# First full kernel for the one-block vision tower: Scharr tokeniser, causal attention, routed expert layer and both layer norms, written in raw Bass with hand-placed semaphores

A Trainium2 kernel in raw Bass, reviewed for correctness before it was run.

## The reference

~~~python
import numpy as np
import jax
import jax.numpy as jnp
def _softmax(x, axis=-1):
    return jax.nn.softmax(x, axis=axis)
def _gelu(x):
    return jax.nn.gelu(x, approximate=True)
def _silu(x):
    return jax.nn.silu(x)
def _sigmoid(x):
    return jax.nn.sigmoid(x)
def _layernorm(x, axis=-1, eps=1e-05):
    m = jnp.mean(x, axis=axis, keepdims=True)
    v = jnp.var(x, axis=axis, keepdims=True)
    return (x - m) / jnp.sqrt(v + eps)
def _scatter_add(tgt, idx, src, axis=0):
    return tgt.at[idx].add(src)
def _segment_sum(src, seg, n):
    return jax.ops.segment_sum(src, seg, n)
kernel_name = 'mk_vit_tower_postln_d1_tok_img1024_r4_4dbc27'
def setup_inputs(seed: int=0):
    np.random.seed(seed)
    _w = jnp.asarray
    def _rec_inputs():
        import jax
        import jax.numpy as jnp
        _rk = jax.random.key(seed)
        x = jax.random.uniform(jax.random.fold_in(_rk, 1), (8, 3, 256, 256), jnp.float32, 0.0, 1)
        return x
    x = _rec_inputs()
    def _L0_tok_setup():
        import jax, jax.numpy as jnp
        import numpy as np
        _GRAY_W = (0.2989, 0.587, 0.114)
        key = jax.random.key(seed)
        x = jax.random.uniform(key, (32, 3, 256, 256), dtype=jnp.float32)
        sx = jnp.array([[-3.0, 0.0, 3.0], [-10.0, 0.0, 10.0], [-3.0, 0.0, 3.0]], dtype=jnp.float32)
        scharr = jnp.stack([sx, sx.T])[:, None, :, :]
        return {'x': x, 'scharr': scharr}
    _L0_tok_all = _L0_tok_setup()
    _L0_tok_in = {k: v for k, v in _L0_tok_all.items() if k in ('scharr',)}
    del _L0_tok_all
    def _L0_attn_setup():
        import jax, jax.numpy as jnp
        import numpy as np
        D = 256
        key = jax.random.key(seed)
        ks = jax.random.split(key, 7)
        s = 1.0 / np.sqrt(D)
        X = jax.random.normal(ks[0], (4, 512, D), dtype=jnp.float32)
        Wq = jax.random.uniform(ks[1], (D, D), jnp.float32, -s, s)
        Wk = jax.random.uniform(ks[2], (D, D), jnp.float32, -s, s)
        Wv = jax.random.uniform(ks[3], (D, D), jnp.float32, -s, s)
        bq = jax.random.uniform(ks[4], (D,), jnp.float32, -s, s)
        bk = jax.random.uniform(ks[5], (D,), jnp.float32, -s, s)
        bv = jax.random.uniform(ks[6], (D,), jnp.float32, -s, s)
        return {'X': X, 'Wq': Wq, 'bq': bq, 'Wk': Wk, 'bk': bk, 'Wv': Wv, 'bv': bv}
    _L0_attn_all = _L0_attn_setup()
    _L0_attn_in = {k: v for k, v in _L0_attn_all.items() if k in ('Wq', 'bq', 'Wk', 'bk', 'Wv', 'bv')}
    del _L0_attn_all
    def _L0_ffn_setup():
        import jax, jax.numpy as jnp
        import numpy as np
        N_EXPERTS = 8
        CAP_FACTOR = 1.25
        BATCH, SEQ, DMODEL, DFF = (4, 512, 256, 1024)
        key = jax.random.key(seed)
        k0, k1, k2, k3 = jax.random.split(key, 4)
        x = jax.random.normal(k0, (BATCH, SEQ, DMODEL), dtype=jnp.float32)
        Wr = jax.random.normal(k1, (DMODEL, N_EXPERTS), dtype=jnp.float32) * 0.02
        W1 = jax.random.normal(k2, (N_EXPERTS, DMODEL, DFF), dtype=jnp.float32) * 0.02
        W2 = jax.random.normal(k3, (N_EXPERTS, DFF, DMODEL), dtype=jnp.float32) * 0.02
        return {'x': x, 'Wr': Wr, 'W1': W1, 'W2': W2}
    _L0_ffn_all = _L0_ffn_setup()
    _L0_ffn_in = {k: v for k, v in _L0_ffn_all.items() if k in ('Wr', 'W1', 'W2')}
    del _L0_ffn_all
    return {'x': x, 'L0_tok_scharr': _L0_tok_in['scharr'], 'L0_attn_Wq': _L0_attn_in['Wq'], 'L0_attn_bq': _L0_attn_in['bq'], 'L0_attn_Wk': _L0_attn_in['Wk'], 'L0_attn_bk': _L0_attn_in['bk'], 'L0_attn_Wv': _L0_attn_in['Wv'], 'L0_attn_bv': _L0_attn_in['bv'], 'L0_ffn_Wr': _L0_ffn_in['Wr'], 'L0_ffn_W1': _L0_ffn_in['W1'], 'L0_ffn_W2': _L0_ffn_in['W2']}
def reference(x, L0_tok_scharr, L0_attn_Wq, L0_attn_bq, L0_attn_Wk, L0_attn_bk, L0_attn_Wv, L0_attn_bv, L0_ffn_Wr, L0_ffn_W1, L0_ffn_W2):
    import jax
    import jax.numpy as jnp
    def _L0_tok_ref(x, scharr):
        import jax, jax.numpy as jnp
        import numpy as np
        _GRAY_W = (0.2989, 0.587, 0.114)
        w = jnp.asarray(_GRAY_W, dtype=x.dtype)
        gray = jnp.einsum('bchw,c->bhw', x, w)[:, None]
        edges = jax.lax.conv_general_dilated(gray, scharr, window_strides=(1, 1), padding='SAME', dimension_numbers=('NCHW', 'OIHW', 'NCHW'))
        abs_edges = jnp.sqrt(jnp.square(edges))
        edge = abs_edges.sum(axis=1) / 2
        return edge
    def _L0_attn_ref(X, Wq, bq, Wk, bk, Wv, bv):
        import jax, jax.numpy as jnp
        import numpy as np
        D = 256
        N, S, Dm = X.shape
        scale = jnp.asarray(Dm ** 0.5, X.dtype)
        Q = jnp.einsum('nsd,ed->nse', X, Wq) + bq
        K = jnp.einsum('nsd,ed->nse', X, Wk) + bk
        V = jnp.einsum('nsd,ed->nse', X, Wv) + bv
        scores = jnp.einsum('nqd,nkd->nqk', Q, K) / scale
        causal = jnp.triu(jnp.ones((S, S), dtype=bool), k=1)
        scores = jnp.where(causal, -jnp.inf, scores)
        weights = jax.nn.softmax(scores, axis=-1)
        return jnp.einsum('nqk,nkd->nqd', weights, V)
    def _L0_ffn_ref(x, Wr, W1, W2):
        import jax, jax.numpy as jnp
        import numpy as np
        N_EXPERTS = 8
        CAP_FACTOR = 1.25
        BATCH, SEQ, DMODEL, DFF = (4, 512, 256, 1024)
        B, S, D = x.shape
        E = W1.shape[0]
        cap = int(CAP_FACTOR * B * S / E)
        t = x.reshape(-1, D)
        probs = jax.nn.softmax(t @ Wr, axis=-1)
        idx = jnp.argmax(probs, axis=-1)
        pmax = jnp.max(probs, axis=-1)
        onehot = jax.nn.one_hot(idx, E, dtype=jnp.int32)
        pos = jnp.sum(jnp.cumsum(onehot, axis=0) * onehot, axis=-1) - 1
        kept = pos < cap
        flat = idx * cap + jnp.minimum(pos, cap - 1)
        disp = jnp.zeros((E * cap, D), t.dtype).at[flat].add(t * kept[:, None].astype(t.dtype))
        ein = disp.reshape(E, cap, D)
        h = jax.nn.relu(jnp.einsum('ecd,edf->ecf', ein, W1))
        eout = jnp.einsum('ecf,efd->ecd', h, W2).reshape(E * cap, D)
        comb = jnp.where(kept[:, None], eout[flat], t)
        factor = jnp.where(kept, pmax, jnp.ones_like(pmax))
        out = (comb * factor[:, None]).reshape(B, S, D)
        return out
    h = _L0_tok_ref(x, L0_tok_scharr)
    h = _layernorm(h + _L0_attn_ref(h, L0_attn_Wq, L0_attn_bq, L0_attn_Wk, L0_attn_bk, L0_attn_Wv, L0_attn_bv), axis=-1)
    h = _layernorm(h + _L0_ffn_ref(h, L0_ffn_Wr, L0_ffn_W1, L0_ffn_W2), axis=-1)
    return h
_drawn_inputs = setup_inputs
def setup_inputs(seed=0):
    import zlib
    import numpy as np
    out = dict(_drawn_inputs(seed))
    spreads = {}
    factors = {'L0_attn_bq': 8.0,
     'L0_attn_bk': 8.0,
     'L0_attn_bv': 2.831,
     'L0_ffn_Wr': 2.828,
     'L0_ffn_W1': 3.063}
    for name, (base, spread) in spreads.items():
        noise = np.random.default_rng([zlib.crc32(name.encode()), seed]).standard_normal(out[name].shape)
        drawn = base * np.exp(spread * noise) if base else spread * noise
        out[name] = jnp.asarray(drawn.astype(out[name].dtype))
    for name, factor in factors.items():
        out[name] = (out[name] * factor).astype(out[name].dtype)
    return out
~~~

## The kernel

A first version; none has passed the check yet.

The kernel computes the whole tower in one launch, with the engines software-pipelined over the eight pictures and then over the eight experts. The Scharr filter runs as banded matmuls over a padded gray image, and attention folds Wq and Wk into one matrix so that scores need a single projection. Routing finds each token's running position by matmuls with triangular and all-ones matrices. Kept rows are scattered into a DRAM table of capacity slots and dropped rows go straight to the output. Each expert then reads its 320 slots, runs two matmuls, normalises, and scatters rows back by the token id carried in the row.

~~~python
from contextlib import ExitStack
import concourse.bass as bass
from concourse import mybir
P = 128
ALU = mybir.AluOpType
ACT = mybir.ActivationFunctionType
AX_X = mybir.AxisListType.X
F32 = mybir.dt.float32
BF16 = mybir.dt.bfloat16
U32 = mybir.dt.uint32
GRAY = (0.2989, 0.587, 0.114)
EPS = 1e-5
MASKED = -3.0e38
CAP_FACTOR = 1.25
NOWHERE = 1 << 20
def vit_tower_kernel(
    nc: bass.Bass,
    x: bass.AP,
    scharr: bass.AP,
    Wq: bass.AP,
    bq: bass.AP,
    Wk: bass.AP,
    bk: bass.AP,
    Wv: bass.AP,
    bv: bass.AP,
    Wr: bass.AP,
    W1: bass.AP,
    W2: bass.AP,
    out: bass.AP,
):
    B, CH, S, D = x.shape
    E, _, F = W1.shape
    DC, SC, FC = D // P, S // P, F // P
    T = B * S
    CAP = int(CAP_FACTOR * T / E)
    TAPS = 3
    BW = P + 4
    BN = P + 2
    ROW = D + 2
    SLOTS = [(i, min(P, CAP - i)) for i in range(0, CAP, P)]
    NS = len(SLOTS)
    SCALE = float(D) ** -0.5
    assert D == 2 * P and S == 2 * P and CH == 3 and F % P == 0
    dispatched = nc.dram_tensor("dispatched", [E * CAP, ROW], F32, kind="Internal").ap()
    out_rows = out.rearrange("b s d -> (b s) d")
    with ExitStack() as ctx:
        def sb(name, shape, dt=F32):
            return ctx.enter_context(nc.sbuf_tensor(name, shape, dt))
        def sem(name):
            return ctx.enter_context(nc.semaphore(name))
        bank = [ctx.enter_context(nc.psum_tensor(f"bank{i}", [P, 512], F32)) for i in range(8)]
        ident = sb("ident", [P, P])
        causal = sb("causal", [P, S])
        tri = sb("tri", [P, P], BF16)
        ones = sb("ones", [P, P], BF16)
        tap_mask = sb("tap_mask", [P, TAPS, BW])
        taps = sb("taps", [P, 2 * TAPS * TAPS])
        half_taps = sb("half_taps", [P, 2 * TAPS * TAPS])
        band = sb("band", [P, TAPS, 2, BW])
        rank = sb("rank", [P, SC, E])
        token_id = sb("token_id", [P, T // P], U32)
        token_idf = sb("token_idf", [P, T // P])
        minus_half = sb("minus_half", [P, 4])
        blank = sb("blank", [P, ROW])
        wq = sb("wq", [P, DC, D])
        wk = sb("wk", [P, DC, D])
        wv = sb("wv", [P, DC, D])
        wvT = sb("wvT", [P, DC, D])
        wqk = sb("wqk", [P, DC, D])
        bqc = sb("bqc", [P, DC])
        bkc = sb("bkc", [P, DC])
        bvb = sb("bvb", [P, D])
        wr = sb("wr", [P, DC, E])
        key_bias = sb("key_bias", [P, DC])
        row_bias = sb("row_bias", [P, DC])
        bias_dot = sb("bias_dot", [P, 1])
        NW = 3
        w1 = sb("w1", [P, NW, DC, F])
        w2 = sb("w2", [P, NW, FC, D])
        pix = sb("pix", [P, 2, CH, SC, D])
        red = sb("red", [P, 2, SC, D])
        gray = sb("gray", [P, 2, SC, D + 2])
        edges_abs = sb("edges_abs", [P, DC, 2, S])
        xT = sb("xT", [P, 2, DC, S])
        xb = sb("xb", [P, 2, SC, D])
        yT = sb("yT", [P, DC, S])
        val = sb("val", [P, 2, SC, D])
        score = sb("score", [P, SC, S])
        rmax = sb("rmax", [P, 2, SC])
        rowc = sb("rowc", [P, SC])
        rowcs = sb("rowcs", [P, SC])
        mrow = sb("mrow", [P, SC])
        nbias = sb("nbias", [P, SC])
        prob = sb("prob", [P, SC, S])
        psumr = sb("psumr", [P, 2, SC])
        rinv = sb("rinv", [P, 2, SC])
        probT = sb("probT", [P, S + P])
        resid = sb("resid", [P, 2, SC, D])
        stats = sb("stats", [P, SC, 6])
        mv = sb("mv", [P, SC, 2])
        ve = sb("ve", [P, SC])
        rstd = sb("rstd", [P, SC])
        nmr = sb("nmr", [P, SC])
        trow = sb("trow", [P, 2, SC, ROW])
        tT = sb("tT", [P, DC, S])
        stats2 = sb("stats2", [P, SC, 6])
        mv2 = sb("mv2", [P, SC, 2])
        ve2 = sb("ve2", [P, SC])
        rstd2 = sb("rstd2", [P, SC])
        sc2 = sb("sc2", [P, SC])
        nmr2 = sb("nmr2", [P, SC])
        lone = sb("lone", [P, 2, SC, D])
        lmax = sb("lmax", [P, SC])
        hit = sb("hit", [P, SC, E])
        hrank = sb("hrank", [P, SC, E])
        best = sb("best", [P, SC])
        onehot = sb("onehot", [P, SC, E], BF16)
        onehots = sb("onehots", [P, B + 1, E], BF16)
        lsub = sb("lsub", [P, SC, E])
        lexp = sb("lexp", [P, SC, E])
        lsum = sb("lsum", [P, SC])
        mine = sb("mine", [P, SC, E])
        place = sb("place", [P, SC])
        over = sb("over", [P, SC])
        base = sb("base", [P, SC])
        slot = sb("slot", [P, 2, SC], U32)
        alone = sb("alone", [P, 2, SC], U32)
        keptn = sb("keptn", [P, SC])
        ein = sb("ein", [P, 2, NS, ROW])
        einT = sb("einT", [P, 2, DC, CAP])
        hT = sb("hT", [P, 3, CAP])
        y = sb("y", [P, 2, NS, D])
        ystats = sb("ystats", [P, NS, 6])
        ymv = sb("ymv", [P, NS, 2])
        yve = sb("yve", [P, NS])
        yrstd = sb("yrstd", [P, NS])
        ynmr = sb("ynmr", [P, NS])
        z = sb("z", [P, 2, NS, D])
        consts_in = sem("consts_in")
        attn_w_in = sem("attn_w_in")
        w_in = [sem(f"w_in{i}") for i in range(NW)]
        pix_in = [sem(f"pix_in{i}") for i in range(2)]
        blanked = sem("blanked")
        rows_out = [sem(f"rows_out{i}") for i in range(2)]
        lone_out = [sem(f"lone_out{i}") for i in range(2)]
        ein_in = [sem(f"ein_in{i}") for i in range(2)]
        z_out = [sem(f"z_out{i}") for i in range(2)]
        pool_const = sem("pool_const")
        pool_step = sem("pool_step")
        dve_step = sem("dve_step")
        dve_const = sem("dve_const")
        band_ready = sem("band_ready")
        setup_mm = sem("setup_mm")
        setup_ev = sem("setup_ev")
        red_ready = sem("red_ready")
        gray_ready = sem("gray_ready")
        conv_done = sem("conv_done")
        edges_ready = sem("edges_ready")
        xT_ready = sem("xT_ready")
        xnat_done = sem("xnat_done")
        y_done = sem("y_done")
        v_done = sem("v_done")
        xb_ready = sem("xb_ready")
        yT_ready = sem("yT_ready")
        val_ready = sem("val_ready")
        scores_done = sem("scores_done")
        nbias_ready = sem("nbias_ready")
        probs_ready = sem("probs_ready")
        pT_done = sem("pT_done")
        probT_ready = sem("probT_ready")
        attn_done = sem("attn_done")
        resid_ready = sem("resid_ready")
        var_ready = sem("var_ready")
        t_ready = sem("t_ready")
        tT_done = sem("tT_done")
        tT_ready = sem("tT_ready")
        logits_done = sem("logits_done")
        lsub_ready = sem("lsub_ready")
        lexp_ready = sem("lexp_ready")
        onehot_ready = sem("onehot_ready")
        count_done = sem("count_done")
        slot_ready = sem("slot_ready")
        factor_ready = sem("factor_ready")
        var2_ready = sem("var2_ready")
        einT_done = sem("einT_done")
        einT_ready = sem("einT_ready")
        h_done = sem("h_done")
        h_ready = sem("h_ready")
        h_used = sem("h_used")
        lone_ready = sem("lone_ready")
        y_ready = sem("y_ready")
        yvar_ready = sem("yvar_ready")
        z_ready = sem("z_ready")
        block = ctx.enter_context(nc.Block())
        N_SMALL = 6
        dispatched_w = dispatched.rearrange("(k p) r -> p k r", p=P)
        @block.sync
        def _(sp):
            def load_pictures(b):
                if b >= 2:
                    sp.wait_ge(gray_ready, b - 1)
                sp.dma_start(pix[:, b % 2].rearrange("p c s d -> p (c s) d"),
                             x[b].rearrange("c (s p) d -> p (c s) d", p=P)).then_inc(pix_in[b % 2], 16)
            load_pictures(0)
            sp.dma_start(taps[:, :], scharr.rearrange("f o a b -> o (f a b)").broadcast_to([P, 2 * TAPS * TAPS])
                         ).then_inc(consts_in, 16)
            sp.dma_start(wq[:, :, :], Wq.rearrange("(p c) d -> p c d", c=DC)).then_inc(attn_w_in, 16)
            sp.dma_start(wk[:, :, :], Wk.rearrange("(p c) d -> p c d", c=DC)).then_inc(attn_w_in, 16)
            sp.dma_start(wv[:, :, :], Wv.rearrange("(c p) d -> p c d", p=P)).then_inc(attn_w_in, 16)
            sp.dma_start(bqc[:, :], bq.rearrange("(p c) -> p c", c=DC)).then_inc(consts_in, 16)
            sp.dma_start(bkc[:, :], bk.rearrange("(p c) -> p c", c=DC)).then_inc(consts_in, 16)
            sp.dma_start(bvb[:, :], bv.rearrange("(o d) -> o d", o=1).broadcast_to([P, D])).then_inc(consts_in, 16)
            sp.dma_start(wr[:, :, :], Wr.rearrange("(c p) e -> p c e", p=P)).then_inc(consts_in, 16)
            load_pictures(1)
            sp.wait_ge(pool_const, 1)
            for k in range(E * CAP // P):
                sp.dma_start(dispatched_w[:, k, :], blank[:, :]).then_inc(blanked, 16)
            def load_expert(e):
                if e >= NW:
                    sp.wait_ge(h_used, FC * (e - NW + 1))
                sp.dma_start(w1[:, e % NW], W1[e].rearrange("(c p) f -> p c f", p=P)).then_inc(w_in[e % NW], 16)
                sp.dma_start(w2[:, e % NW], W2[e].rearrange("(c p) d -> p c d", p=P)).then_inc(w_in[e % NW], 16)
            for b in range(2, B):
                load_pictures(b)
                if b < 2 + NW:
                    load_expert(b - 2)
            def load_rows(e):
                if e >= 2:
                    sp.wait_ge(einT_done, e - 1)
                    sp.wait_ge(y_ready, e - 1)
                    sp.wait_ge(z_out[e % 2], 16 * NS * (e // 2))
                full = CAP // P
                sp.dma_start(ein[:, e % 2, 0:full, :],
                             dispatched[e * CAP:e * CAP + full * P].rearrange("(j p) r -> p j r", p=P)
                             ).then_inc(ein_in[e % 2], 16)
                sp.dma_start(ein[0:CAP - full * P, e % 2, full, :],
                             dispatched[e * CAP + full * P:(e + 1) * CAP]).then_inc(ein_in[e % 2], 16)
            for i in range(2):
                sp.wait_ge(rows_out[i], 16 * SC * (B // 2))
            load_rows(0)
            load_rows(1)
            for e in range(NW, E):
                load_expert(e)
                load_rows(e - 1)
            load_rows(E - 1)
            for i in range(2):
                sp.wait_ge(lone_out[i], 16 * SC * (B // 2))
                sp.wait_ge(z_out[i], 16 * NS * (E // 2))
        @block.gpsimd
        def _(pool):
            steps = [0]
            def link(ins):
                steps[0] += 1
                ins.then_inc(pool_step, 1)
                pool.wait_ge(pool_step, steps[0])
            link(pool.memset(blank[:, :], 0.0))
            pool.memset(blank[:, D + 1:D + 2].bitcast(U32), NOWHERE).then_inc(pool_const, 1)
            link(pool.memset(tap_mask[:, :, :], 0.0))
            link(pool.affine_select(out=tap_mask[:, :, :], in_=tap_mask[:, :, :], compare_op=ALU.not_equal,
                                    fill=1.0, base=-3, pattern=[[1, TAPS], [1, BW]], channel_multiplier=-1))
            pool.memset(gray[:, :, :, :], 0.0).then_inc(pool_const, 1)
            link(pool.memset(ident[:, :], 0.0))
            pool.affine_select(out=ident[:, :], in_=ident[:, :], compare_op=ALU.not_equal, fill=1.0,
                               base=0, pattern=[[-1, P]], channel_multiplier=1).then_inc(pool_const, 1)
            link(pool.memset(causal[:, :], 0.0))
            link(pool.affine_select(out=causal[:, S - P:S], in_=causal[:, S - P:S], compare_op=ALU.is_ge,
                                    fill=MASKED, base=0, pattern=[[-1, P]], channel_multiplier=1))
            link(pool.memset(tri[:, :], 1.0))
            link(pool.affine_select(out=tri[:, :], in_=tri[:, :], compare_op=ALU.is_ge, fill=0.0,
                                    base=0, pattern=[[1, P]], channel_multiplier=-1))
            link(pool.memset(ones[:, :], 1.0))
            link(pool.memset(onehots[:, 0, :], 0.0))
            link(pool.memset(ymv[:, :, :], 1.0))
            link(pool.memset(minus_half[:, :], -0.5))
            link(pool.iota(rank[:, :, :], pattern=[[0, SC], [-1, E]], base=E, channel_multiplier=0,
                           allow_small_or_imprecise_dtypes=True))
            link(pool.iota(token_id[:, :], pattern=[[P, T // P]], base=0, channel_multiplier=1))
            pool.iota(token_idf[:, :], pattern=[[P, T // P]], base=0, channel_multiplier=1,
                      allow_small_or_imprecise_dtypes=True).then_inc(pool_const, 1)
            def norm_rows(b):
                pool.wait_ge(var_ready, b + 1)
                link(pool.tensor_tensor(rstd[:, :], ve[:, :], minus_half[:, 0:SC], ALU.pow))
                link(pool.tensor_tensor(nmr[:, :], mv[:, :, 0], rstd[:, :], ALU.mult))
                link(pool.tensor_scalar(nmr[:, :], nmr[:, :], -1.0, 0.0, ALU.mult, ALU.add))
                if b >= 2:
                    pool.wait_ge(rows_out[b % 2], 16 * SC * (b // 2))
                    pool.wait_ge(tT_done, b - 1)
                link(pool.tensor_copy(trow[:, b % 2, :, D + 1:D + 2].bitcast(U32),
                                      token_id[:, SC * b:SC * b + SC].unsqueeze(2)))
                for s in range(SC):
                    pool.tensor_scalar(trow[:, b % 2, s, 0:D], resid[:, b % 2, s, :], rstd[:, s:s + 1],
                                       nmr[:, s:s + 1], ALU.mult, ALU.add).then_inc(t_ready, 1)
                pool.wait_ge(t_ready, SC * (b + 1))
            def norm_lone(b):
                pool.wait_ge(var2_ready, b + 1)
                link(pool.tensor_tensor(rstd2[:, :], ve2[:, :], minus_half[:, 0:SC], ALU.pow))
                link(pool.tensor_scalar(sc2[:, :], rstd2[:, :], 2.0, 0.0, ALU.mult, ALU.add))
                link(pool.tensor_tensor(nmr2[:, :], mv2[:, :, 0], sc2[:, :], ALU.mult))
                link(pool.tensor_scalar(nmr2[:, :], nmr2[:, :], -1.0, 0.0, ALU.mult, ALU.add))
                if b >= 2:
                    pool.wait_ge(lone_out[b % 2], 16 * SC * (b // 2))
                for s in range(SC):
                    pool.tensor_scalar(lone[:, b % 2, s, :], trow[:, b % 2, s, 0:D], sc2[:, s:s + 1],
                                       nmr2[:, s:s + 1], ALU.mult, ALU.add).then_inc(lone_ready, 1)
                pool.wait_ge(lone_ready, SC * (b + 1))
            def scatter(b):
                pool.wait_ge(slot_ready, b + 1)
                pool.wait_ge(factor_ready, b + 1)
                if b == 0:
                    pool.wait_ge(blanked, 16 * (E * CAP // P))
                for s in range(SC):
                    pool.indirect_dma_start(
                        dispatched, bass.IndirectOffsetOnAxis(ap=slot[:, b % 2, s:s + 1], axis=0),
                        trow[:, b % 2, s, :], None, bounds_check=E * CAP - 1, oob_is_err=False
                    ).then_inc(rows_out[b % 2], 16)
                for s in range(SC):
                    pool.indirect_dma_start(
                        out_rows, bass.IndirectOffsetOnAxis(ap=alone[:, b % 2, s:s + 1], axis=0),
                        lone[:, b % 2, s, :], None, bounds_check=T - 1, oob_is_err=False
                    ).then_inc(lone_out[b % 2], 16)
            for i in range(B + 2):
                if 1 <= i <= B:
                    norm_rows(i - 1)
                    norm_lone(i - 1)
                if 2 <= i:
                    scatter(i - 2)
            def norm_out(e):
                pool.wait_ge(yvar_ready, e + 1)
                link(pool.tensor_tensor(yrstd[:, :], yve[:, :], minus_half[:, 0:NS], ALU.pow))
                link(pool.tensor_tensor(ynmr[:, :], ymv[:, :, 0], yrstd[:, :], ALU.mult))
                link(pool.tensor_scalar(ynmr[:, :], ynmr[:, :], -1.0, 0.0, ALU.mult, ALU.add))
                if e >= 2:
                    pool.wait_ge(z_out[e % 2], 16 * NS * (e // 2))
                for j, (_, n) in enumerate(SLOTS):
                    pool.tensor_scalar(z[0:n, e % 2, j, :], y[0:n, e % 2, j, :], yrstd[0:n, j:j + 1],
                                       ynmr[0:n, j:j + 1], ALU.mult, ALU.add).then_inc(z_ready, 1)
                pool.wait_ge(z_ready, NS * (e + 1))
                for j, (_, n) in enumerate(SLOTS):
                    pool.indirect_dma_start(
                        out_rows,
                        bass.IndirectOffsetOnAxis(ap=ein[0:n, e % 2, j, D + 1:D + 2].bitcast(U32), axis=0),
                        z[0:n, e % 2, j, :], None, bounds_check=T - 1, oob_is_err=False
                    ).then_inc(z_out[e % 2], 16)
            for e in range(E):
                norm_out(e)
        @block.scalar
        def _(act):
            steps = [0]
            def scale_red(b):
                act.wait_ge(pix_in[b % 2], 16 * (b // 2 + 1))
                if b >= 2:
                    act.wait_ge(gray_ready, b - 1)
                act.activation(red[:, b % 2], pix[:, b % 2, 0], ACT.Copy, scale=GRAY[0]).then_inc(red_ready, 1)
            def edges(b):
                if b >= 1:
                    act.wait_ge(xT_ready, b)
                for c in range(DC):
                    act.wait_ge(conv_done, DC * b + c + 1)
                    act.activation(edges_abs[:, c].rearrange("p f s -> p (f s)"), bank[c][:, :], ACT.Abs
                                   ).then_inc(edges_ready, 1)
            def project(b):
                act.wait_ge(y_done, b + 1)
                if b >= 1:
                    act.wait_ge(scores_done, b)
                for c in range(DC):
                    ins = act.activation(yT[:, c, :], bank[3][:, c * S:(c + 1) * S], ACT.Identity,
                                         bias=key_bias[:, c:c + 1])
                ins.then_inc(yT_ready, 1)
                act.wait_ge(v_done, b + 1)
                if b >= 2:
                    act.wait_ge(attn_done, b - 1)
                act.activation(val[:, b % 2].rearrange("p s d -> p (s d)"), bank[4][:, :], ACT.Copy
                               ).then_inc(val_ready, 1)
            def probs(b):
                act.wait_ge(nbias_ready, b + 1)
                if b >= 1:
                    act.wait_ge(pT_done, b)
                if b >= 2:
                    act.wait_ge(resid_ready, b - 1)
                for s in range(SC):
                    n = (s + 1) * P
                    ins = act.activation(prob[:, s, 0:n], score[:, s, 0:n], ACT.Exp, bias=nbias[:, s:s + 1],
                                         scale=SCALE, accum_out=psumr[:, b % 2, s:s + 1])
                ins.then_inc(probs_ready, 1)
            def prob_t(b):
                act.wait_ge(pT_done, b + 1)
                if b >= 1:
                    act.wait_ge(attn_done, b)
                act.activation(probT[:, :], bank[7][:, 0:S + P], ACT.Copy).then_inc(probT_ready, 1)
            def t_t(b):
                act.wait_ge(tT_done, b + 1)
                if b >= 1:
                    act.wait_ge(logits_done, b)
                act.activation(tT[:, :, :].rearrange("p c s -> p (c s)"), bank[2][:, :], ACT.Copy
                               ).then_inc(tT_ready, 1)
            def route_exp(b):
                act.wait_ge(lsub_ready, b + 1)
                act.activation(lexp[:, :, :], lsub[:, :, :], ACT.Exp).then_inc(lexp_ready, 1)
            scale_red(0)
            scale_red(1)
            act.wait_ge(setup_mm, 1)
            for c in range(DC):
                ins = act.activation(wvT[:, c, :], bank[2][:, c * D:(c + 1) * D], ACT.Copy)
            ins.then_inc(setup_ev, 1)
            edges(0)
            act.wait_ge(setup_ev, 3)
            for i in range(B + 1):
                if i >= 1:
                    prob_t(i - 1)
                if i < B:
                    project(i)
                    if i + 2 < B:
                        scale_red(i + 2)
                    probs(i)
                    if i + 1 < B:
                        edges(i + 1)
                if i >= 1:
                    t_t(i - 1)
                    route_exp(i - 1)
            def ein_t(e):
                act.wait_ge(einT_done, e + 1)
                if e >= 2:
                    act.wait_ge(h_done, FC * (e - 1))
                for c, bk_ in enumerate((3, 7)):
                    ins = act.activation(einT[:, e % 2, c, :], bank[bk_][:, 0:CAP], ACT.Copy)
                ins.then_inc(einT_ready, 1)
            def hidden(e, j):
                n = FC * e + j
                act.wait_ge(h_done, n + 1)
                if n >= 3:
                    act.wait_ge(h_used, n - 2)
                act.activation(hT[:, n % 3, :], bank[n % 3][:, 0:CAP], ACT.Relu).then_inc(h_ready, 1)
            ein_t(0)
            for e in range(E):
                for j in range(FC):
                    hidden(e, j)
                    if j == 5 and e + 1 < E:
                        ein_t(e + 1)
        @block.vector
        def _(dve):
            steps = [0]
            def link(ins):
                steps[0] += 1
                ins.then_inc(dve_step, 1)
                dve.wait_ge(dve_step, steps[0])
            dve.wait_ge(consts_in, 16 * 5)
            dve.wait_ge(pool_const, 2)
            link(dve.tensor_scalar(half_taps[:, :], taps[:, :], 0.5, None, ALU.mult))
            for f in range(2):
                for dx in range(TAPS):
                    for dy in range(TAPS):
                        k = (f * TAPS + dy) * TAPS + dx
                        if dy == 0:
                            link(dve.tensor_scalar(band[:, dx, f, :], tap_mask[:, dy, :], half_taps[:, k:k + 1],
                                                   None, ALU.mult))
                        else:
                            ins = dve.scalar_tensor_tensor(band[:, dx, f, :], tap_mask[:, dy, :],
                                                           half_taps[:, k:k + 1], band[:, dx, f, :],
                                                           ALU.mult, ALU.add)
                            if dy < TAPS - 1:
                                link(ins)
                    ins.then_inc(band_ready, 1)
            def make_gray(b):
                dve.wait_ge(red_ready, b + 1)
                if b >= 2:
                    dve.wait_ge(conv_done, DC * (b - 1))
                g = gray[:, b % 2, :, 1:D + 1]
                link(dve.scalar_tensor_tensor(red[:, b % 2], pix[:, b % 2, 1], GRAY[1], red[:, b % 2],
                                              ALU.mult, ALU.add))
                dve.scalar_tensor_tensor(g, pix[:, b % 2, 2], GRAY[2], red[:, b % 2],
                                         ALU.mult, ALU.add).then_inc(gray_ready, 1)
            def tokens(b):
                if b >= 2:
                    dve.wait_ge(scores_done, b - 1)
                dve.wait_ge(edges_ready, DC * (b + 1))
                ins = dve.tensor_tensor(xT[:, b % 2], edges_abs[:, :, 0, :], edges_abs[:, :, 1, :], ALU.add)
                ins.then_inc(xT_ready, 1)
            def residual_in(b):
                dve.wait_ge(xnat_done, b + 1)
                for s in range(SC):
                    ins = dve.tensor_tensor(xb[:, b % 2, s, :], bank[2][:, s * D:(s + 1) * D], bvb[:, :], ALU.add)
                ins.then_inc(xb_ready, 1)
            def softmax_max(b):
                dve.wait_ge(scores_done, b + 1)
                if b >= 1:
                    dve.wait_ge(probs_ready, b)
                link(dve.tensor_scalar(rowc[:, :], bank[7][:, S + P:S + P + SC], bias_dot[:, 0:1], None, ALU.add))
                for s in range(SC):
                    n = (s + 1) * P
                    link(dve.tensor_tensor_reduce(score[:, s, 0:n], bank[6][:, s * S:s * S + n],
                                                  causal[:, S - n:S], 1.0, MASKED, ALU.add, ALU.max,
                                                  rmax[:, b % 2, s:s + 1]))
                link(dve.tensor_tensor(mrow[:, :], rmax[:, b % 2, :], rowc[:, :], ALU.add))
                link(dve.tensor_tensor(mrow[:, :], rowc[:, :], mrow[:, :], ALU.subtract))
                dve.tensor_scalar(nbias[:, :], mrow[:, :], SCALE, None, ALU.mult).then_inc(nbias_ready, 1)
            def softmax_sum(b):
                dve.wait_ge(probs_ready, b + 1)
                link(dve.reciprocal(rinv[:, b % 2, :], psumr[:, b % 2, :]))
            def attend(b):
                dve.wait_ge(attn_done, b + 1)
                if b >= 2:
                    dve.wait_ge(t_ready, SC * (b - 1))
                for s in range(SC):
                    ins = dve.scalar_tensor_tensor(resid[:, b % 2, s, :], bank[5][:, s * D:(s + 1) * D],
                                                   rinv[:, b % 2, s:s + 1], xb[:, b % 2, s, :], ALU.mult, ALU.add)
                    if s < SC - 1:
                        link(ins)
                link2(ins)
                for s in range(SC):
                    link(dve.bn_stats(stats[:, s, :], resid[:, b % 2, s, :]))
                if b >= 1:
                    dve.wait_ge(t_ready, SC * b)
                for s in range(SC):
                    link(dve.bn_aggr(mv[:, s, :], stats[:, s, :]))
                dve.tensor_scalar(ve[:, :], mv[:, :, 1], EPS, None, ALU.add).then_inc(var_ready, 1)
            resids = [0]
            def link2(ins):
                resids[0] += 1
                ins.then_inc(resid_ready, 1)
                dve.wait_ge(resid_ready, resids[0])
            def lone_stats(b):
                dve.wait_ge(t_ready, SC * (b + 1))
                if b >= 1:
                    dve.wait_ge(lone_ready, SC * b)
                for s in range(SC):
                    link(dve.bn_stats(stats2[:, s, :], trow[:, b % 2, s, 0:D]))
                for s in range(SC):
                    link(dve.bn_aggr(mv2[:, s, :], stats2[:, s, :]))
                dve.tensor_scalar(ve2[:, :], mv2[:, :, 1], 4.0, EPS, ALU.mult, ALU.add).then_inc(var2_ready, 1)
            def route(b):
                dve.wait_ge(logits_done, b + 1)
                logits = bank[5][:, 0:SC * E].rearrange("p (s e) -> p s e", e=E)
                link(dve.tensor_reduce(lmax[:, :], logits, AX_X, ALU.max))
                peak = lmax[:, :].unsqueeze(2).broadcast_to([P, SC, E])
                dve.tensor_tensor(lsub[:, :, :], logits, peak, ALU.subtract).then_inc(lsub_ready, 1)
                link(dve.tensor_tensor(hit[:, :, :], logits, peak, ALU.is_equal))
                link(dve.tensor_tensor(hrank[:, :, :], hit[:, :, :], rank[:, :, :], ALU.mult))
                link(dve.tensor_reduce(best[:, :], hrank[:, :, :], AX_X, ALU.max))
                link(dve.tensor_tensor(onehot[:, :, :], rank[:, :, :],
                                       best[:, :].unsqueeze(2).broadcast_to([P, SC, E]), ALU.is_equal))
                link(dve.tensor_tensor(onehots[:, b + 1, :], onehots[:, b, :], onehot[:, 0, :], ALU.add))
                dve.tensor_tensor(onehots[:, b + 1, :], onehots[:, b + 1, :], onehot[:, 1, :], ALU.add
                                  ).then_inc(onehot_ready, 1)
                dve.wait_ge(lexp_ready, b + 1)
                link(dve.tensor_reduce(lsum[:, :], lexp[:, :, :], AX_X, ALU.add))
                dve.reciprocal(trow[:, b % 2, :, D], lsum[:, :]).then_inc(factor_ready, 1)
            def assign(b):
                dve.wait_ge(count_done, b + 1)
                count = bank[5][:, SC * E:2 * SC * E].rearrange("p (s e) -> p s e", e=E)
                link(dve.tensor_tensor(mine[:, :, :], onehot[:, :, :], count, ALU.mult))
                link(dve.tensor_reduce(place[:, :], mine[:, :, :], AX_X, ALU.add))
                link(dve.tensor_scalar(base[:, :], best[:, :], -float(CAP), float(E * CAP - 1), ALU.mult, ALU.add))
                link(dve.tensor_scalar(over[:, :], place[:, :], float(CAP), float(NOWHERE), ALU.is_gt, ALU.mult))
                link(dve.tensor_tensor(base[:, :], base[:, :], place[:, :], ALU.add))
                if b >= 2:
                    dve.wait_ge(rows_out[b % 2], 16 * SC * (b // 2))
                    dve.wait_ge(lone_out[b % 2], 16 * SC * (b // 2))
                link(dve.tensor_tensor(slot[:, b % 2, :], base[:, :], over[:, :], ALU.add))
                link(dve.tensor_scalar(keptn[:, :], over[:, :], -1.0, float(NOWHERE), ALU.mult, ALU.add))
                dve.tensor_tensor(alone[:, b % 2, :], keptn[:, :], token_idf[:, SC * b:SC * b + SC], ALU.add
                                  ).then_inc(slot_ready, 1)
            make_gray(0)
            make_gray(1)
            dve.wait_ge(setup_mm, 2)
            for c in range(DC):
                ins = dve.tensor_copy(wqk[:, c, :], bank[3][:, c * D:(c + 1) * D])
            ins.then_inc(setup_ev, 1)
            link(dve.tensor_copy(key_bias[:, :], bank[4][:, 0:DC]))
            link(dve.tensor_copy(row_bias[:, :], bank[4][:, DC:2 * DC]))
            dve.tensor_copy(bias_dot[:, :], bank[4][:, 2 * DC:2 * DC + 1]).then_inc(setup_ev, 1)
            dve.wait_ge(pool_const, 4)
            tokens(0)
            for i in range(B + 2):
                if i >= 2:
                    assign(i - 2)
                if i < B:
                    residual_in(i)
                if 1 <= i <= B:
                    attend(i - 1)
                if i < B:
                    softmax_max(i)
                    if i + 2 < B:
                        make_gray(i + 2)
                    softmax_sum(i)
                    if i + 1 < B:
                        tokens(i + 1)
                if 1 <= i <= B:
                    lone_stats(i - 1)
                    route(i - 1)
            def expert_out(e):
                dve.wait_ge(h_used, FC * (e + 1))
                if e >= 2:
                    dve.wait_ge(z_ready, NS * (e - 1))
                for j, (_, n) in enumerate(SLOTS):
                    ins = dve.scalar_tensor_tensor(y[0:n, e % 2, j, :], bank[4 + j][0:n, 0:D],
                                                   ein[0:n, e % 2, j, D:D + 1], ein[0:n, e % 2, j, 0:D],
                                                   ALU.mult, ALU.add)
                    if j < NS - 1:
                        link(ins)
                ins.then_inc(y_ready, 1)
                dve.wait_ge(y_ready, e + 1)
                for j, (_, n) in enumerate(SLOTS):
                    link(dve.bn_stats(ystats[0:n, j, :], y[0:n, e % 2, j, :]))
                if e >= 1:
                    dve.wait_ge(z_ready, NS * e)
                for j, (_, n) in enumerate(SLOTS):
                    link(dve.bn_aggr(ymv[0:n, j, :], ystats[0:n, j, :]))
                dve.tensor_scalar(yve[:, :], ymv[:, :, 1], EPS, None, ALU.add).then_inc(yvar_ready, 1)
            for e in range(E):
                expert_out(e)
        @block.tensor
        def _(pe):
            def setup():
                pe.wait_ge(attn_w_in, 16 * 3)
                pe.wait_ge(pool_const, 3)
                for c in range(DC):
                    for k in range(DC):
                        ins = pe.transpose(bank[2][:, c * D + k * P:c * D + (k + 1) * P],
                                           wv[:, k, c * P:(c + 1) * P], ident[:, :])
                ins.then_inc(setup_mm, 1)
                pe.wait_ge(consts_in, 16 * 5)
                for c in range(DC):
                    for k in range(DC):
                        pe.matmul(bank[3][:, c * D:(c + 1) * D], wq[:, k, c * P:(c + 1) * P], wk[:, k, :],
                                  start=(k == 0), stop=(k == DC - 1))
                for c in range(DC):
                    for k in range(DC):
                        pe.matmul(bank[4][:, c:c + 1], wk[:, k, c * P:(c + 1) * P], bqc[:, k:k + 1],
                                  start=(k == 0), stop=(k == DC - 1))
                for c in range(DC):
                    for k in range(DC):
                        pe.matmul(bank[4][:, DC + c:DC + c + 1], wq[:, k, c * P:(c + 1) * P], bkc[:, k:k + 1],
                                  start=(k == 0), stop=(k == DC - 1))
                for k in range(DC):
                    ins = pe.matmul(bank[4][:, 2 * DC:2 * DC + 1], bqc[:, k:k + 1].broadcast_to([P, P]),
                                    bkc[:, k:k + 1], start=(k == 0), stop=(k == DC - 1))
                ins.then_inc(setup_mm, 1)
            def convolve(b):
                pe.wait_ge(gray_ready, b + 1)
                for c in range(DC):
                    if b >= 1:
                        pe.wait_ge(edges_ready, DC * (b - 1) + c + 1)
                    acc = bank[c][:, :].rearrange("p (f s) -> p f s", f=2)
                    for k in range(SC):
                        to = acc[:, :, 0:BN] if k == 0 else acc[:, :, S - BN:S]
                        src = slice(2, 2 + BN) if k == 0 else slice(0, BN)
                        for dx in range(TAPS):
                            ins = pe.matmul(to, gray[:, b % 2, k, c * P + dx:c * P + dx + P],
                                            band[:, dx, :, src], start=(k == 0 and dx == 0),
                                            stop=(k == SC - 1 and dx == TAPS - 1), skip_group_check=True)
                    ins.then_inc(conv_done, 1)
            def project(b):
                pe.wait_ge(xT_ready, b + 1)
                if b >= 1:
                    pe.wait_ge(tT_ready, b - 1) if b >= 2 else None
                for s in range(SC):
                    for c in range(DC):
                        ins = pe.transpose(bank[2][:, s * D + c * P:s * D + (c + 1) * P],
                                           xT[:, b % 2, c, s * P:(s + 1) * P], ident[:, :])
                ins.then_inc(xnat_done, 1)
                if b >= 1:
                    pe.wait_ge(yT_ready, b)
                for c in range(DC):
                    for k in range(DC):
                        ins = pe.matmul(bank[3][:, c * S:(c + 1) * S], wqk[:, k, c * P:(c + 1) * P],
                                        xT[:, b % 2, k, :], start=(k == 0), stop=(k == DC - 1))
                ins.then_inc(y_done, 1)
                if b >= 1:
                    pe.wait_ge(val_ready, b)
                for s in range(SC):
                    for k in range(DC):
                        ins = pe.matmul(bank[4][:, s * D:(s + 1) * D], xT[:, b % 2, k, s * P:(s + 1) * P],
                                        wvT[:, k, :], start=(k == 0), stop=(k == DC - 1))
                ins.then_inc(v_done, 1)
            def scores(b):
                pe.wait_ge(yT_ready, b + 1)
                if b >= 1:
                    pe.wait_ge(nbias_ready, b)
                    pe.wait_ge(probT_ready, b)
                for s in range(SC):
                    for k in range(DC):
                        pe.matmul(bank[7][:, S + P + s:S + P + s + 1], xT[:, b % 2, k, s * P:(s + 1) * P],
                                  row_bias[:, k:k + 1], start=(k == 0), stop=(k == DC - 1))
                for s in range(SC):
                    n = (s + 1) * P
                    for k in range(DC):
                        ins = pe.matmul(bank[6][:, s * S:s * S + n], yT[:, k, s * P:(s + 1) * P],
                                        xT[:, b % 2, k, 0:n], start=(k == 0), stop=(k == DC - 1))
                ins.then_inc(scores_done, 1)
            def prob_t(b):
                pe.wait_ge(probs_ready, b + 1)
                pe.transpose(bank[7][:, 0:P], prob[:, 0, 0:P], ident[:, :])
                pe.transpose(bank[7][:, P:2 * P], prob[:, 1, 0:P], ident[:, :])
                pe.transpose(bank[7][:, 2 * P:3 * P], prob[:, 1, P:2 * P], ident[:, :]).then_inc(pT_done, 1)
            def attend(b):
                pe.wait_ge(probT_ready, b + 1)
                pe.wait_ge(val_ready, b + 1)
                if b >= 1:
                    pe.wait_ge(slot_ready, b)
                pe.matmul(bank[5][:, 0:D], probT[:, 0:P], val[:, b % 2, 0, :], start=True, stop=True)
                pe.matmul(bank[5][:, D:2 * D], probT[:, P:2 * P], val[:, b % 2, 0, :], start=True, stop=False)
                pe.matmul(bank[5][:, D:2 * D], probT[:, 2 * P:3 * P], val[:, b % 2, 1, :], start=False, stop=True
                          ).then_inc(attn_done, 1)
            def turn(b):
                pe.wait_ge(t_ready, SC * (b + 1))
                pe.wait_ge(xb_ready, min(b + 2, B))
                for c in range(DC):
                    for s in range(SC):
                        ins = pe.transpose(bank[2][:, c * S + s * P:c * S + (s + 1) * P],
                                           trow[:, b % 2, s, c * P:(c + 1) * P], ident[:, :])
                ins.then_inc(tT_done, 1)
                pe.wait_ge(tT_ready, b + 1)
                for s in range(SC):
                    for k in range(DC):
                        ins = pe.matmul(bank[5][:, s * E:(s + 1) * E], tT[:, k, s * P:(s + 1) * P], wr[:, k, :],
                                        start=(k == 0), stop=(k == DC - 1))
                ins.then_inc(logits_done, 1)
            def count(b):
                pe.wait_ge(onehot_ready, b + 1)
                o = SC * E
                pe.matmul(bank[5][:, o:o + E], ones[:, :], onehots[:, b, :], start=True, stop=False)
                pe.matmul(bank[5][:, o:o + E], tri[:, :], onehot[:, 0, :], start=False, stop=True)
                pe.matmul(bank[5][:, o + E:o + 2 * E], ones[:, :], onehots[:, b, :], start=True, stop=False)
                pe.matmul(bank[5][:, o + E:o + 2 * E], ones[:, :], onehot[:, 0, :], start=False, stop=False)
                pe.matmul(bank[5][:, o + E:o + 2 * E], tri[:, :], onehot[:, 1, :], start=False, stop=True
                          ).then_inc(count_done, 1)
            setup()
            pe.wait_ge(band_ready, 2 * TAPS)
            convolve(0)
            pe.wait_ge(setup_ev, 3)
            for i in range(B + 2):
                if 1 <= i <= B:
                    prob_t(i - 1)
                if i >= 2:
                    count(i - 2)
                if i < B:
                    project(i)
                if 1 <= i <= B:
                    attend(i - 1)
                if i < B:
                    scores(i)
                    if i + 1 < B:
                        convolve(i + 1)
                if 1 <= i <= B:
                    turn(i - 1)
            def ein_t(e):
                pe.wait_ge(ein_in[e % 2], 32 * (e // 2 + 1))
                if e >= 1:
                    pe.wait_ge(einT_ready, e)
                for c, bk_ in enumerate((3, 7)):
                    for j, (o, n) in enumerate(SLOTS):
                        ins = pe.transpose(bank[bk_][:, o:o + n], ein[0:n, e % 2, j, c * P:(c + 1) * P],
                                           ident[0:n, 0:n])
                ins.then_inc(einT_done, 1)
            def hidden(e, j):
                n = FC * e + j
                if j == 0:
                    pe.wait_ge(w_in[e % NW], 32 * (e // NW + 1))
                    pe.wait_ge(einT_ready, e + 1)
                if n >= 3:
                    pe.wait_ge(h_ready, n - 2)
                for k in range(DC):
                    ins = pe.matmul(bank[n % 3][:, 0:CAP], w1[:, e % NW, k, j * P:(j + 1) * P],
                                    einT[:, e % 2, k, :], start=(k == 0), stop=(k == DC - 1))
                ins.then_inc(h_done, 1)
            def expert_out(e, j):
                n = FC * e + j
                pe.wait_ge(h_ready, n + 1)
                if j == 0 and e >= 1:
                    pe.wait_ge(y_ready, e)
                for i, (o, w) in enumerate(SLOTS):
                    ins = pe.matmul(bank[4 + i][0:w, 0:D], hT[:, n % 3, o:o + w], w2[:, e % NW, j, :],
                                    start=(j == 0), stop=(j == FC - 1))
                ins.then_inc(h_used, 1)
            ein_t(0)
            for e in range(E):
                for j in range(FC):
                    hidden(e, j)
                    if j == 5 and e + 1 < E:
                        ein_t(e + 1)
                    if j >= 2:
                        expert_out(e, j - 2)
                for j in range(FC - 2, FC):
                    expert_out(e, j)
_INS = ['x', 'L0_tok_scharr', 'L0_attn_Wq', 'L0_attn_bq', 'L0_attn_Wk', 'L0_attn_bk', 'L0_attn_Wv', 'L0_attn_bv',
        'L0_ffn_Wr', 'L0_ffn_W1', 'L0_ffn_W2']
_OUTS = [((8, 256, 256), 'float32')]
def kernel(**inputs):
    import numpy as _np
    import concourse.bacc as _bacc
    from concourse import mybir as _mybir
    from concourse.bass_utils import run_bass_kernel_spmd as _run
    nc = _bacc.Bacc("TRN2", target_bir_lowering=False, num_devices=1)
    arrays, args = {}, []
    for name in _INS:
        a = _np.ascontiguousarray(inputs[name])
        arrays[f"in_{name}_dram"] = a
        args.append(nc.dram_tensor(f"in_{name}_dram", a.shape, _mybir.dt.from_np(a.dtype), kind="ExternalInput").ap())
    for i, (shape, dtype) in enumerate(_OUTS):
        dt = _mybir.dt.from_np(_np.dtype(dtype))
        args.append(nc.dram_tensor(f"out_{i}_dram", shape, dt, kind="ExternalOutput").ap())
    vit_tower_kernel(nc, *args)
    r = _run(nc, [arrays], core_ids=[0])
    got = tuple(r.results[0][f"out_{i}_dram"] for i in range(len(_OUTS)))
    return got[0]
~~~

## The check

The check is the build for the chip, then a run in the instruction-level simulator with its race detector on. The run must end, and the outputs must be finite and agree with the reference within bounds. The ways it can end:

A. it passes
B. a data race: two accesses to the same memory (SBUF, PSUM or DRAM) that nothing orders, a PSUM bank conflict among them
C. a semaphore race: a wait that different increments can meet, or an increment or clear that is not ordered with a wait and can change what the wait sees
D. deadlock or hang: instructions wait on each other for ever, whether the build finds the cycle, the simulator stops, or the run times out
E. NaN or inf turns up in an output or on the way
F. wrong values: finite, but they differ from the reference by more than the check allows
G. a read of memory that was never written or still holds another tile's data, or an access out of bounds
H. the build refuses the kernel: no space, an operand or instruction that the hardware rules do not allow, or a check of the builder such as low-precision accumulation
I. the chip stops the program with an error

## The review, before the run

Sizes: B=8, DC=SC=2, FC=8, CAP=320, SLOTS of 128/128/64, ROW=258. SBUF needs about 150 KB per partition, PSUM exactly eight banks, and about 62 semaphores are used.

**PSUM banks**
- Banks 0/1: `convolve` waits `edges_ready, DC * (b - 1) + c + 1`. Safe.
- Bank 2 serves both x transposes and t transposes. `turn(b)` waits `xb_ready, min(b + 2, B)`, and `project(b)` waits `tT_ready, b - 1` for b>=2. `project(1)` has no direct wait. It is covered because `prob_t(0)` waits `probs_ready`, which follows `nbias_ready`, which DVE raises after `residual_in(0)`.
- Bank 5 holds attention, logits and counts. `turn` waits `t_ready`, `count` waits `onehot_ready` after the logits were read, and the next `attend` waits `slot_ready, b`. Safe.
- Bank 7: `scores` waits `nbias_ready` and `probT_ready`. Safe.
- Experts: `h_ready, n - 2` guards banks 0–2, `einT_ready, e` guards 3 and 7, and `y_ready, e` guards 4–6. First use after the attention phase is covered through `ein_in`, `rows_out` and `slot_ready`.

**Written bits**
Only the first `convolve` matmul starts. Columns 126–129 accumulate and 130–255 of each filter overwrite, because start clears the whole 2 KiB bank on the written quadrants (the Trainium skill, PSUM page). Other groups sharing a bank run one after another. The three open expert groups sit in separate banks.

**Counts**
- `consts_in` gets five DMAs and is awaited at 80. `attn_w_in` gets three and is awaited at 48. `setup_ev` totals 3 and is awaited only at 3.
- `blanked` reaches 320. `rows_out` and `lone_out` end at 128 each, `z_out` at 192.
- `w_in` and `ein_in` take two DMAs per round and are awaited in steps of 32. A new round is issued only after the reader has passed its wait.

**Deadlock**
- Iteration i traced on all engines: `count(i-2)` precedes `attend(i-1)` on PE, and `assign(i-2)` precedes DVE's `attend(i-1)`. Pool's `scatter(i-2)` comes after both norms, whose inputs DVE produces in the same iteration.
- SP: `load_expert(3)` needs `h_used` 8, which needs only rows 0 and 1. `load_rows(2)` then precedes `ein_t(2)` inside expert 1.
- ACT's `hidden(e, 5)` needs `expert_out` through j=2, issued before PE's `ein_t(e+1)`. No cycle found.

**Reuse and same-engine dependencies**
- `trow` reuse waits for the scatter, for `tT_done` and, through Pool's own `norm_lone`, for the DVE statistics.
- `slot`/`alone` wait for both scatters. `mv`/`ve`, `resid`, `psumr`, `onehot` and `lexp` each have a covering wait.
- Dependent DVE and Pool steps go through `link` or a later wait.

**Uninitialised reads**
`ymv` is preset to 1.0 for the 64 missing partitions of the last slot. `ein`, `y` and `z` are touched only on `0:n`. Every `dispatched` row is blanked first. Gray borders are zeroed.

**Layout and numerics**
- The band has a one at j = p + 3 - dy, so source slices 2:132 and 0:130 hit output rows 0–129 and 126–255.
- `base` is e*320 - 1, plus the inclusive count. A dropped token gets index 2^20 or more and is skipped by the bound, and kept tokens are skipped in `alone` the same way.
- The masked value stays finite and its exp is 0. A dropped row uses 4·var+eps and scale 2, matching LN(2t).
- Float32 rounding should flip very few argmaxes, if any.

**Least trusted**
- The indirect scatters in flight together are disjoint only by index values. A detector that treats `dispatched` or `out_rows` as wholly written would object.
- DVE's `reciprocal(trow[:, b % 2, :, D], ...)` is unordered with Pool's `norm_lone` reading `trow[..., 0:D]`. The bytes are disjoint but interleaved.
- Builder acceptance of Pool `ALU.pow`, positional `tensor_tensor_reduce`, and a zero-step stationary operand in the `bias_dot` matmul cannot be confirmed by reading.

Chances: A 53%, B 14%, C 3%, D 4%, E 3%, F 8%, G 3%, H 11%, I 1%.

Forecast: A.

## The result

The version passed the check.

## Why

The pass shows that the build accepted the kernel, the run ended, the detector reported nothing and the outputs were within bounds. No run leaves a part out, so the reasons below come from the code. The slips are not run.

**Convolution in one bank.** Only the first matmul of each bank starts: `start=(k == 0 and dx == 0)`. Row chunk 0 writes output rows 0–129 of each filter, and chunk 1 writes rows 126–255. Rows 126–129 have their written bit set and add. Rows 130–255 have it clear and are overwritten first. With `start=(dx == 0)`, chunk 1's first matmul would clear the bits and overwrite rows 126–129, which loses chunk 0's share.

**Bank 2, shared by two transposes.** From picture 2 on, `project(b)` waits for `tT_ready` to reach b - 1, so ACT has copied `turn(b-2)` out. `project(1)` has no such wait, but `prob_t(0)` comes before it on PE. Its `probs_ready` follows `nbias_ready`, which DVE raises after `residual_in(0)` in code order. In `turn`, the `min` in `pe.wait_ge(xb_ready, min(b + 2, B))` matters: `xb_ready` ends at 8, and a plain b + 2 would ask for 9 at the last picture and hang.

**Bank 5, three users in the picture phase.** `turn` writes logits after `t_ready`, which follows DVE's read of the attention result. `count` writes after `onehot_ready`, which follows the last logits read. The next `attend` waits `pe.wait_ge(slot_ready, b)`, raised by `assign(b-1)`. On PE `count(i-2)` stands before `attend(i-1)`. Were it placed after, `attend` would wait on `slot_ready`, `assign` on `count_done`, and `count` would sit behind `attend`: a cycle.

**Scattered rows.** All 20 blanking DMAs must land before the first scatter: `pool.wait_ge(blanked, 16 * (E * CAP // P))`, that is 320. SP waits for both `rows_out` semaphores to reach 128 before `load_rows(0)`. An unused slot carries `NOWHERE` as its id, above T - 1, so its row is skipped. With a blank id of 0, every unused slot would write over output row 0.

**Routing arithmetic.** `base` is 320e - 1, and the inclusive count makes it a zero-based slot. `ALU.is_gt` against 320 drops exactly the tokens whose zero-based position is 320 or more, as the reference does. These values, and 2^20 plus them, are exact in float32. A dropped row uses 4·var + eps and a scale of 2, which is the norm of 2t.

**The 64-row last slot.** The DVE step that writes `yve[:, :]` and Pool's `ynmr` product read all 128 partitions of `ymv`, while `bn_aggr` writes only 64 in the last column. `link(pool.memset(ymv[:, :, :], 1.0))` fills the rest, and DVE waits `dve.wait_ge(pool_const, 4)` later. Without it, memory that was never written would be read.

**Reuse in the expert phase.** `load_rows(e)` waits for the transposes, the residual add and the `z` scatters of expert e - 2, which are the three readers of that `ein` half. `load_expert(e)` waits for `h_used` to reach 8(e - 2), so all matmuls of expert e - 3, the readers of that weight buffer, are done.

**What is not settled.** The last `lone` scatters and the first `z` scatters are not ordered by a semaphore. They touch different rows only because a token is either kept or dropped. The pass shows no report, not how the detector judged this. It also does not show how close the outputs came to the bounds, whether a token changed expert, or which waits are redundant.

## On a chip

By the Trainium skill's page on PSUM, two engines in one bank and quadrant at the same time raise an error on the chip, so the chains that order the banks, 2, 5 and 7 among them, must also hold under real timing. The ScalarE page reports Exp off by up to 165 ULP on the inputs it measured. The routing argmax is taken before its own Exp, but the attention weights that feed the logits pass through Exp, so a token with nearly tied logits could go to another expert there. That out-of-range scatter rows are skipped on the chip rests on the code's `bounds_check` and `oob_is_err=False` alone; no chip run is shown.

## The review in hindsight

The forecast was right. The deciding steps were following `project(1)` to its cover through `prob_t(0)` and `probs_ready` where no direct wait stands, and checking the code order of `count`, `attend` and `assign` on PE and DVE. The treatment of the convolution's single start and of the `ymv` preset also named the lines on which the result rests.

The places it trusted least did no harm in this run. The scatters separated only by index values drew no report, and neither did the factor column of `trow` written beside Pool's reads. Pool's `ALU.pow`, the positional `tensor_tensor_reduce` and the zero-step stationary operand were all accepted by the build.

A real but small gap is the closing remark on argmax flips. It says float32 rounding should flip very few, with no estimate of logit gaps or of what one flip costs in the output. The pass does not show the number either.

## What to carry to other kernels

When several pipeline stages share a PSUM bank, list every user and follow each wait back to the read that frees the bank, including first trips that skip a wait and last trips where a look-ahead count could exceed the total.
When matmul groups are open together in one bank and quadrant, or add into the same columns, check that the first matmul issued there carries the start flag and covers the quadrants of the rest (or, on trn2, that a VectorE memset set the region to 0.0 first and the first matmul does not start either), and that no later one starts, since a start clears the written bits of the whole bank in the quadrants it writes.
When a table has partial tiles or unused slots and the unused part is read, find the line that gives it a harmless value and the wait that orders it before the first reader.
